# A change to a kernel

A Trainium2 kernel in raw Bass. Each change is traced through the code before it is run; then its result is given, and at the end why.

## The inputs

The reference program's inputs, by name, type and shape:

~~~text
x: float32 [32, 32, 128]
itok_B_0_7: int32 [32]
itok_B_6_14: int32 [32]
itok_B_0_15: int32 [32]
itok_B_0_2: int32 [32]
L0_cond_Wi: float32 [8, 128, 512]
L0_cond_bi: float32 [8, 512]
L0_cond_Wo: float32 [8, 512, 128]
L0_cond_bo: float32 [8, 128]
L0_cond_gamma: float32 [8, 128]
L0_cond_beta: float32 [8, 128]
L1_cond_ln_g: float32 [128]
L1_cond_ln_b: float32 [128]
L1_cond_subj_emb: float32 [32, 64]
L1_cond_hyp_w1: float32 [64, 128]
L1_cond_hyp_b1: float32 [128]
L1_cond_hyp_w2: float32 [128, 128]
L1_cond_hyp_b2: float32 [128]
L1_cond_sty_w1: float32 [128, 64]
L1_cond_sty_b1: float32 [64]
L1_cond_sty_w2: float32 [64, 256]
L1_cond_sty_b2: float32 [256]
L1_cond_router_w: float32 [128, 8]
L1_cond_exp_w1: float32 [8, 128, 512]
L1_cond_exp_b1: float32 [8, 512]
L1_cond_exp_w2: float32 [8, 512, 128]
L1_cond_exp_b2: float32 [8, 128]
L2_cond_down_W: float32 [32, 128]
L2_cond_down_b: float32 [32]
L2_cond_up_W: float32 [128, 32]
L2_cond_up_b: float32 [128]
L2_cond_expert_W: float32 [16, 32, 32]
L2_cond_expert_b: float32 [16, 32]
L2_cond_domain_emb: float32 [16, 32]
L2_cond_ln_gamma: float32 [128]
L2_cond_ln_beta: float32 [128]
L3_cond_w1_nr: float32 [128, 128]
L3_cond_b1_nr: float32 [128]
L3_cond_w2_nr: float32 [128, 128]
L3_cond_b2_nr: float32 [128]
L3_cond_w1_tsr: float32 [128, 128]
L3_cond_b1_tsr: float32 [128]
L3_cond_w2_tsr: float32 [128, 128]
L3_cond_b2_tsr: float32 [128]
L3_cond_w1_sr: float32 [128, 256]
L3_cond_b1_sr: float32 [256]
L3_cond_w2_sr: float32 [256, 128]
L3_cond_b2_sr: float32 [128]
L3_cond_w3_sr: float32 [128, 128]
L3_cond_b3_sr: float32 [128]
L3_cond_gamma: float32 [128]
L3_cond_beta: float32 [128]
~~~

## The kernel

This version passes the check below. Parts that the changes do not touch are left out, as marked.

~~~python
import concourse.bass as bass
from concourse import mybir
from contextlib import ExitStack
F32 = mybir.dt.float32
F32R = mybir.dt.float32r
BF16 = mybir.dt.bfloat16
I32 = mybir.dt.int32
U32 = mybir.dt.uint32
ALU = mybir.AluOpType
ACT = mybir.ActivationFunctionType
AX = mybir.AxisListType
P = 128
D = 128
B, S = 32, 32
NTOK = B * S
GRP = P // S
NG = NTOK // P
NH = 2
GH = NG // NH
BH = B // NH
T = NTOK // NH
FF = 512
NF = FF // P
E0, E1, NSUBJ = 8, 8, 32
# ... lines 25 to 30 stand in the diff
PT = PG * P
NE = NH * E1
NU = 3
NR = 3
# ... lines 35 to 39 left out
NCOL = C_EB1 + E1 * NF
# ... lines 41 to 50 left out
NROW = 1152
RW = 8 * NROW // P
def build_program(nc, in_x_nat, in_x_t, in_ids_row, in_ids_all, in_ids_j, in_cols, in_mats, in_rows,
                  in_bcast, in_l2tab, in_wi, in_wo, in_w1, out):
    ctx = ExitStack()
    with ctx:
        def sb(name, shape, dt=F32):
            return ctx.enter_context(nc.sbuf_tensor(name, shape, dt))
        def sem(name):
            return ctx.enter_context(nc.semaphore(name))
        x_nat = sb("x_nat", [P, NG, D])
        x_t = sb("x_t", [P, NTOK])
        ids_row = sb("ids_row", [1, B], I32)
        ids_all = sb("ids_all", [P, 4, B], I32)
        ids_f = sb("ids_f", [P, 4, B])
        ids_j = sb("ids_j", [P, NG], I32)
# ... lines 67 to 70 left out
        rows_q = sb("rows_q", [P, 3, RW], BF16)
        rows3 = sb("rows3", [96, NROW], BF16)
        w1_hi = sb("w1_hi", [P, E1, FF], F32R)
        w1_lo = sb("w1_lo", [P, E1, FF], F32R)
        w2_hi = sb("w2_hi", [P, E1, FF], F32R)
        w2_lo = sb("w2_lo", [P, E1, FF], F32R)
        wi_all = sb("wi_all", [P, E0, FF])
        wi_sel0 = sb("wi_sel0", [P, GRP, FF])
        wo_sel0 = sb("wo_sel0", [P, GRP, FF])
        oh0 = sb("oh0", [96, NTOK], BF16)
        ohc = x_t[0:96, 0:NTOK // 2].bitcast(BF16)
# ... lines 82 to 85 left out
        iota8 = sb("iota8", [P, E1], I32)
# ... lines 87 to 96 left out
        with nc.sbuf_tensor("wi_sel1", [P, GRP, FF], F32) as wi_sel1, \
                nc.sbuf_tensor("wo_sel1", [P, GRP, FF], F32) as wo_sel1:
            pass
        hid_hi0 = sb("hid_hi0", [P, NF, T], F32R)
# ... lines 101 to 116 stand in the diff
        h0t = sb("h0t", [P, 2, FF])
        res0 = sb("res0", [P, 2, D])
        y0 = sb("y0", [P, 2, D])
        stat0 = sb("stat0", [P, 2, 6])
# ... lines 121 to 127 left out
        hn = sb("hn", [P, T])
        cen = h2 = hn
        tsum = sb("tsum", [P, 2, PS])
        tmean = sb("tmean", [P, 2, PS])
        sq = z1[:, :, :].rearrange("p g d -> p (g d)")
# ... lines 133 to 138 stand in the diff
        top = sb("top", [P, GH, 8])
        topi = sb("topi", [P, GH, 8], U32)
        topf = sb("topf", [P, GH, 8])
        dif = sb("dif", [P, GH])
        ratio = sb("ratio", [P, GH])
        wtop = sb("wtop", [P, 3, GH])
        eq1 = sb("eq1", [P, GH, E1])
        eq2 = sb("eq2", [P, GH, E1])
        combf = sb("combf", [P, GH, E1])
        comb4 = sb("comb4", [P, GH, P])
        part = sb("part", [P, GH, E1], BF16)
        comb3_t = sb("comb3_t", [96, NH, T], BF16)
        comb_t = sq
        sel8 = sb("sel8", [96, E1], BF16)
        gb = sb("gb", [P, 2, T])
        gated = sb("gated", [P, 2, T])
        acc = sb("acc", [P, NH, T])
        r1 = sb("r1", [P, NR, T])
        l2g = sb("l2g", [P, NG, A2 + 2])
        l2i_f = sb("l2i_f", [P, NG])
        l2i = sb("l2i", [P, NG], I32)
        l2b = sb("l2b", [P, NG])
        old = wi_all[:, :, :].rearrange("p e n -> p (e n)")
        old_wi = wi_sel0[:, :, :].rearrange("p j n -> p (j n)")
        old_wo = wo_sel0[:, :, :].rearrange("p j n -> p (j n)")
        def groups(ap):
            return ap.rearrange("p (g d) -> p g d", d=D)
        bd_h = groups(old[:, 0:2 * T])
        bd_w = groups(old[:, 2 * T:4 * T])
        x3 = groups(old[:, 4 * T:6 * T])
        tt = old[:, 6 * T:7 * T]
        zz = groups(old[:, 7 * T:8 * T])
        a_l3 = old_wi.rearrange("p (k t) -> p k t", k=4)
        a_sr2 = old_wo[:, 0:T]
        mats_l3 = old_wo[:, T:T + NMAT - MAT_EARLY]
# ... lines 174 to 202 left out
        ld_idrow = sem("ld_idrow")
        ld_ids = sem("ld_ids")
        ld_idj = sem("ld_idj")
        ld_mats = sem("ld_mats")
# ... lines 207 to 218 stand in the diff
        const_dve = sem("const_dve")
        const_pool = sem("const_pool")
        rows_split = sem("rows_split")
        oh_ready = sem("oh_ready")
        ohc_ready = sem("ohc_ready")
        cmask_ready = sem("cmask_ready")
        l2i_ready = sem("l2i_ready")
        bd_zero = sem("bd_zero")
        bd_ready = sem("bd_ready")
        sty_mm = sem("sty_mm")
# ... lines 229 to 235 stand in the diff
        h0t_done = sem("h0t_done")
        dn0_done = sem("dn0_done")
        var0_ready = sem("var0_ready")
        rs0_ready = sem("rs0_ready")
# ... lines 240 to 259 left out
        w_hi = sem("w_hi")
        w_lo_pool = sem("w_lo_pool")
        w_lo_dve = sem("w_lo_dve")
# ... lines 263 to 296 left out
        def wait_r1_used(eng, u):
            n, f = u // NF, u % NF
            if f == NF - 1:
                eng.wait_ge(lo_pool, 2 * n + 2)
            elif f % 2 == 0:
                eng.wait_ge(lo_dve, 2 * n + f // 2 + 1)
            else:
                eng.wait_ge(lo_pool, 2 * n + 1)
        def wait_hidden_free(eng, n):
            if n == 0:
                eng.wait_ge(up0_done, GH)
# ... lines 308 to 317 stand in the diff
        @block.sync
        def _(sp):
# ... lines 320 to 326 stand in the diff
                def fetch(g, src, dst, done):
                    for j in range(GRP):
                        b = GRP * g + j
# ... lines 330 to 366 stand in the diff
            for c in range(NH):
                sp.wait_ge(y_ready, c + 1)
                sp.dma_start(out[:, c * GH:(c + 1) * GH, :], zz).then_inc(st_out, 16)
            sp.wait_ge(st_out, 16 * NH)
        @block.tensor
        def _(pe):
            ident = mat("ident")
            def style():
                pe.wait_ge(ld_mats, 16)
                pe.wait_ge(oh_ready, 1)
                pe.matmul(S0[0:64, 0:B], mat("subj", NSUBJ), ohs[:], start=True, stop=True).then_inc(sty_mm, 1)
                pe.wait_ge(sty_ev, 1)
                pe.matmul(S1[:, 0:B], mat("hyp_w1", 64), se_t[:], start=True, stop=True).then_inc(sty_mm, 1)
                pe.wait_ge(sty_ev, 2)
                pe.matmul(S0[:, 0:B], mat("hyp_w2"), hy1[:], start=True, stop=True).then_inc(sty_mm, 1)
                pe.wait_ge(sty_ev, 3)
                pe.matmul(S1[0:64, 0:B], mat("sty_w1"), hy2[:], start=True, stop=True).then_inc(sty_mm, 1)
                pe.wait_ge(sty_ev, 4)
                w = mat("sty_w2", 64)
                pe.matmul(S0[:, 0:B], w[:, 0:D], st1[:], start=True, stop=True).then_inc(sty_mm, 1)
                pe.matmul(S1[:, 0:B], w[:, D:2 * D], st1[:], start=True, stop=True).then_inc(sty_mm, 1)
            def l0_up(g):
# ... lines 389 to 402 stand in the diff
                    pe.wait_ge(gelu0_done, g - 1)
                bank = bank_up(g)
                pe.matmul(bank, oh0[:, P * g:P * g + P], rows3[:, R_BI:R_BI + FF], start=True, stop=False,
                          skip_group_check=True)
                for j in range(GRP):
                    mm = pe.matmul(bank[S * j:S * j + S, :], x_t[:, P * g + S * j:P * g + S * j + S],
                                   wi_sel(g)[:, j, :], start=False, stop=True, skip_group_check=True)
                mm.then_inc(up0_done, 1)
            def l0_turn(g):
                pe.wait_ge(gelu0_done, g + 1)
                if g >= GH:
                    pe.wait_ge(h0t_done, g)
                elif g >= 2:
                    pe.wait_ge(h0t_done, g - 1)
                for f in range(NF):
                    mm = pe.transpose(bank_tr(g)[:, P * f:P * f + P], h0[:, g % 2, P * f:P * f + P], ident)
                mm.then_inc(tr0_done, 1)
            def l0_down(g):
                pe.wait_ge(h0t_done, g + 1)
                if g >= GH:
# ... lines 423 to 429 stand in the diff
                for f in range(NF):
                    for j in range(GRP):
                        mm = pe.matmul(bank[S * j:S * j + S, 0:D],
                                       h0t[:, g % 2, P * f + S * j:P * f + S * j + S],
                                       wo_sel(g)[:, j, P * f:P * f + P], start=False,
                                       stop=f == NF - 1, skip_group_check=True)
                mm.then_inc(dn0_done, 1)
            def z_turn(q):
                pe.wait_ge(z1_ready, PG * (q + 1))
                for i in range(PG * (q % 2), PG * (q % 2) + PG):
                    mm = pe.transpose(bank_z(q)[:, P * i:P * i + P], z1[:, i, :], ident)
                mm.then_inc(zt_done, 1)
            def route(c):
                pe.wait_ge(h2_ready, 2 * c + 2)
                for i in range(GH):
                    mm = pe.matmul(bank_route(c)[:, E1 * i:E1 * i + E1], h2[:, P * i:P * i + P], mat("router"),
                                   start=True, stop=True)
                mm.then_inc(route_mm, 1)
# ... lines 448 to 452 left out
            def acc_start(c):
                pe.wait_ge(combt_ready, c + 1)
                pe.matmul(bank_route(c), mat("exp_b2", E1, 96), comb_t[96:96 + E1, :], start=True, stop=False,
                          skip_group_check=True)
                for i in range(GH):
                    mm = pe.matmul(bank_route(c)[:, P * i:P * i + P], x1[:, GH * c + i, :], ident, start=False, stop=True,
                                   skip_group_check=True)
                mm.then_inc(acc_mm, 1)
            def l1_up(n):
# ... lines 462 to 468 stand in the diff
                for f in range(NF):
                    u = NF * n + f
                    if u >= NU:
                        pe.wait_ge(relu_done, u - NU + 1)
                        if (u - NU) % NF == NF - 1:
                            pe.wait_ge(hi_act, (u - NU) // NF + 1)
                    whi, wlo = w1_hi[:, e, P * f:P * f + P], w1_lo[:, e, P * f:P * f + P]
                    pe.matmul(bank_u(u), whi, hi, start=True, stop=False)
                    pe.matmul(bank_u(u), whi, lo, start=False, stop=False)
                    pe.matmul(bank_u(u), wlo, hi, start=False, stop=True).then_inc(up1_done, 1)
            def l1_weight(n):
                c, e = n // E1, n % E1
                if n == 0:
                    pe.wait_ge(oh_ready, 2)
                if n:
                    pe.wait_ge(gb_ready, n)
                pe.matmul(GB_BANK, sel8[:, e:e + 1].broadcast_to([96, P]), comb3_t[:, c, :], start=True,
                          stop=True).then_inc(gb_mm, 1)
# ... lines 487 to 493 stand in the diff
                pe.wait_ge(lo_pool, 2 * (n + 1))
                if n >= 1:
                    pe.wait_ge(gated_ready, n)
                for f in range(NF):
                    hi, lo = hid_hi[n % 2][:, f, :], hid_lo[n % 2][:, f, :]
                    whi, wlo = w2_hi[:, e, P * f:P * f + P], w2_lo[:, e, P * f:P * f + P]
# ... lines 500 to 503 left out
            def l2_down(c):
                pe.wait_ge(acc_done, E1 * (c + 1))
                xv = acc[:, c, :].rearrange("p (g j s) -> p g j s", g=GH, j=GRP)
                for j in range(GRP):
# ... lines 508 to 518 left out
            def l2_residual(c):
                for i in range(GH):
                    t = slice(P * i, P * i + P)
                    pe.matmul(B2[:, t], oh0[:, t], rows3[:, R_UB:R_UB + D], start=i == 0, stop=False,
# ... lines 523 to 547 left out
            def l3_out(c):
# ... lines 549 to 551 left out
                for part_, buf, w, need in ((0, None, None, 0), (1, a_l3[:, 2, :], "w2_tsr", 1),
# ... lines 553 to 557 left out
                    for i in range(GH):
                        o = B0[:, P * i:P * i + P]
                        g = GH * c + i
                        if part_ == 0:
                            pe.matmul(o, ohc[:, P * g:P * g + P], rows3[:, R_B3:R_B3 + D], start=i == 0,
# ... lines 563 to 567 left out
            def side(k):
                if k == 2:
                    l0_up(GH + 2)
                if k == 3:
                    l0_turn(GH + 2)
                if k == 4:
                    l0_up(GH + 3)
                    l0_down(GH + 2)
                if k == 5:
                    l0_turn(GH + 3)
                if k == 6:
                    l0_down(GH + 3)
                if k == 8:
                    z_turn(2)
                if k == 10:
                    z_turn(3)
                if k == 12:
                    route(1)
# ... lines 586 to 604 left out
                if k == 26:
                    l3_b(0)
                if k == 28:
                    l3_out(0)
# ... lines 609 to 629 stand in the diff
                l1_up(n)
                l1_weight(n - 1)
                side(2 * n)
                l1_down(n - 1)
# ... lines 634 to 646 left out
        def _(act):
            seq = [0]
            def link(ins):
                seq[0] += 1
                ins.then_inc(act_seq, 1)
                act.wait_ge(act_seq, seq[0])
            def style():
                act.wait_ge(ld_ids, 32)
                act.wait_ge(sty_mm, 1)
                nc.scalar.copy(se_t[:], S0[0:64, 0:B]).then_inc(sty_ev, 1)
                act.wait_ge(sty_mm, 2)
                nc.scalar.activation(hy1[:], S1[:, 0:B], ACT.Relu, bias=col(C_HB1)).then_inc(sty_ev, 1)
                act.wait_ge(sty_mm, 3)
                nc.scalar.activation(hy2[:], S0[:, 0:B], ACT.Identity, bias=col(C_HB2)).then_inc(sty_ev, 1)
                act.wait_ge(sty_mm, 4)
                nc.scalar.activation(st1[:], S1[0:64, 0:B], ACT.Relu, bias=col(C_SB1, 64)).then_inc(sty_ev, 1)
                act.wait_ge(sty_mm, 6)
                link(nc.scalar.activation(gam_raw[:], S0[:, 0:B], ACT.Identity, bias=col(C_SB2G)))
                nc.scalar.activation(bet_s[:], S1[:, 0:B], ACT.Identity, bias=col(C_SB2B)).then_inc(sty_act, 1)
                link(nc.scalar.activation(gam_abs[:], gam_raw[:], ACT.Abs))
                link(nc.scalar.activation(gam_exp[:], gam_abs[:], ACT.Exp, scale=-1.0))
                nc.scalar.activation(gam_log[:], gam_exp[:], ACT.Ln, bias=1.0).then_inc(sty_act, 1)
            def gelu0(g):
                act.wait_ge(up0_done, g + 1)
                if g >= 2:
                    act.wait_ge(tr0_done, g - 1)
                nc.scalar.activation(h0[:, g % 2, :], bank_up(g), ACT.Gelu).then_inc(gelu0_done, 1)
            def hidden_t(g):
                act.wait_ge(tr0_done, g + 1)
# ... lines 676 to 693 stand in the diff
                nc.scalar.copy(w2_hi[:, e, :], w_raw(e, 1)).then_inc(w_hi, 1)
            def ln_affine(q):
                act.wait_ge(zt_done, q + 1)
                if q >= 2:
                    act.wait_ge(route_mm, 1)
                    act.wait_ge(h2s_ready, 2)
                t = slice(PT * (q % 2), PT * (q % 2) + PT)
                nc.scalar.activation(hn[:, t], bank_z(q)[:, t], ACT.Identity, bias=col(C_LNB),
                                     scale=col(C_LNG)).then_inc(hn_ready, 1)
            def square(q):
                act.wait_ge(cen_ready, q + 1)
                if q >= 2:
                    act.wait_ge(acc_mm, 1)
                t = slice(PT * (q % 2), PT * (q % 2) + PT)
                nc.scalar.activation(sq[:, t], cen[:, t], ACT.Square).then_inc(sq_ready, 1)
            def acc_copy(c):
                act.wait_ge(acc_mm, c + 1)
                nc.scalar.copy(acc[:, c, :], bank_route(c)).then_inc(acc_ready, 1)
            def relu(n):
                e = n % E1
                for f in range(NF):
                    u = NF * n + f
                    act.wait_ge(up1_done, u + 1)
                    if u >= NR:
                        wait_r1_used(act, u - NR)
                    c = C_EB1 + NF * e + f
                    nc.scalar.activation(r1[:, u % NR, :], bank_u(u), ACT.Relu, bias=col(c)).then_inc(relu_done, 1)
                wait_hidden_free(act, n)
                nc.scalar.activation(hid_hi[n % 2][:, NF - 1, :], bank_u(u), ACT.Relu, bias=col(c)).then_inc(hi_act, 1)
            def weight_copy(n):
# ... lines 724 to 726 left out
                nc.scalar.copy(gb[:, n % 2, :], GB_BANK).then_inc(gb_ready, 1)
# ... lines 728 to 732 left out
            def x3t_copy(c):
# ... lines 734 to 736 left out
                nc.scalar.copy(tt, B1).then_inc(x3t_ready, 1)
# ... lines 738 to 747 left out
            def side(k):
                if k in (2, 4):
                    gelu0(GH + 1 + k // 2)
                if k in (3, 5):
                    hidden_t(GH + 1 + k // 2)
                if k in (8, 10):
                    ln_affine(k // 2 - 2)
                    square(k // 2 - 2)
                if k == 15:
                    acc_copy(1)
# ... lines 758 to 764 left out
                if k == 25:
                    l3_gelu(0, 2)
                    l3_gelu(0, 3)
                if k == 26:
# ... lines 769 to 807 stand in the diff
                side(2 * n)
                side(2 * n + 1)
            weight_copy(NE - 1)
            l2_gelu(1)
# ... lines 812 to 816 left out
        def _(dve):
            V = nc.vector
            seq = [0]
            def link(ins):
                seq[0] += 1
                ins.then_inc(dve_seq, 1)
# ... lines 823 to 825 left out
            def tables():
                V.memset(euler[:], EULER)
                V.memset(half_exp[:], HALF_EXP)
                V.memset(rows3[:], 0.0).then_inc(const_dve, 1)
                dve.wait_ge(ld_rows, 16)
                link(V.tensor_copy(rows_q[:, 0, :], rows_p[:]))
                link(V.tensor_tensor(rows_p[:], rows_p[:], rows_q[:, 0, :], ALU.subtract))
                link(V.tensor_copy(rows_q[:, 1, :], rows_p[:]))
                V.tensor_tensor(rows_q[:, 2, :], rows_p[:], rows_q[:, 1, :], ALU.subtract).then_inc(rows_split, 1)
# ... lines 835 to 847 left out
            def style():
                dve.wait_ge(sty_act, 2)
                link(V.scalar_tensor_tensor(gam_s[:], gam_raw[:], 0.0, gam_log[:], ALU.max, ALU.add))
                link(V.tensor_scalar(gam_s[:], gam_s[:], 1e-8, None, ALU.add))
            def cond_rows():
                dve.wait_ge(up0_done, NG)
                V.tensor_scalar(ohc.rearrange("p (b s) -> p b s", s=S), by_seq(ids_f[0:96, 3, :], B),
                                col(C_P32, 96), None, ALU.is_equal).then_inc(ohc_ready, 1)
            def l2_tables():
                dve.wait_ge(ld_l2, 16 * NG)
                dve.wait_ge(bd_zero, 2)
                for j in range(GRP):
                    rows = slice(A2 * j, A2 * j + A2)
                    V.tensor_copy(bd_w[rows, :, A2 * j:A2 * j + A2], l2g[rows, :, 0:A2])
                V.tensor_tensor(l2b[:], l2g[:, :, A2], l2g[:, :, A2 + 1], ALU.add).then_inc(bd_ready, 1)
            def pick_wi(g):
                if g >= 2:
                    dve.wait_ge(up0_done, g - 1)
# ... lines 866 to 872 stand in the diff
                    ins = V.tensor_copy(wi_sel(g)[:, j:j + 1, :], wi_all[:, bass.ds(e, 1), :])
                ins.then_inc(pick_dve, 1)
            def l0_sum(g):
                dve.wait_ge(dn0_done, g + 1)
                if g == 0:
                    dve.wait_ge(ld_xn, 16)
                i = g % 2
                link(V.tensor_tensor(res0[:, i, :], bank_sm(g)[:, 0:D], x_nat[:, g, :], ALU.add))
                link(V.bn_stats(stat0[:, i, :], res0[:, i, :]))
                if g >= 2:
                    dve.wait_ge(rs0_ready, g - 1)
                V.bn_aggr(mv0[:, i, :], stat0[:, i, :]).then_inc(var0_ready, 1)
            def l0_norm(g):
                i = g % 2
                dve.wait_ge(rs0_ready, g + 1)
                link(V.tensor_scalar(y0[:, i, :], res0[:, i, :], mv0[:, i, 0:1], rs0[:, i, 1:2], ALU.subtract, ALU.mult))
                link(V.tensor_tensor(y0[:, i, :], y0[:, i, :], bank_sm(g)[:, D:2 * D], ALU.mult))
                V.tensor_tensor(x1[:, g, :], y0[:, i, :], bank_sm(g)[:, 2 * D:3 * D], ALU.add).then_inc(x1_ready, 1)
                dve.wait_ge(x1_ready, g + 1)
                link(V.bn_stats(stat1[:, i, :], x1[:, g, :]))
                if g >= 2:
                    dve.wait_ge(rs1_ready, g - 1)
                V.bn_aggr(mv1[:, i, :], stat1[:, i, :]).then_inc(var1_ready, 1)
            def l1_ln(g):
                i = g % 2
                dve.wait_ge(rs1_ready, g + 1)
                if g == GH:
                    dve.wait_ge(acc_mm, 1)
# ... lines 901 to 909 stand in the diff
                dve.wait_ge(hn_ready, q + 1)
                link(V.tensor_reduce(tsum[:, i, :], hv, AX.X, ALU.add))
                link(V.tensor_scalar(tmean[:, i, :], tsum[:, i, :], 1.0 / S, None, ALU.mult))
                V.tensor_tensor(hv, hv, by_seq(tmean[:, i, :], PS), ALU.subtract).then_inc(cen_ready, 1)
            def time_norm_b(q):
                i = q % 2
                dve.wait_ge(sq_ready, q + 1)
# ... lines 917 to 922 stand in the diff
                seqs = slice(PS * q, PS * q + PS)
                h2v = h2[:, t].rearrange("p (b s) -> p b s", s=S)
                link(V.tensor_tensor(tscale[:, i, :], trs[:, i, 1, :], gam_s[:, seqs], ALU.mult))
# ... lines 926 to 929 left out
                V.tensor_tensor(h2_lo[:, c, t], h2[:, t], h2_hi[:, c, t].bitcast(F32), ALU.subtract).then_inc(h2s_ready, 1)
            def top2(c):
                dve.wait_ge(route_mm, c + 1)
                link(V.tensor_copy(logit[:], bank_route(c)[:, 0:GH * E1].rearrange("p (g e) -> p g e", e=E1)))
                for i in range(GH):
                    ins = V.max(top[:, i, :], logit[:, i, :])
                link(ins)
                V.tensor_tensor(dif[:], top[:, :, 1], top[:, :, 0], ALU.subtract).then_inc(dif_ready, 1)
                for i in range(GH):
                    ins = V.max_index(topi[:, i, :], top[:, i, :], logit[:, i, :])
                link(ins)
                link(V.tensor_copy(topf[:], topi[:]))
                ids = iota8[:].unsqueeze(1).broadcast_to([P, GH, E1])
                V.tensor_tensor(eq1[:], ids, topf[:, :, 0:1].broadcast_to([P, GH, E1]), ALU.is_equal)
                link(V.tensor_tensor(eq2[:], ids, topf[:, :, 1:2].broadcast_to([P, GH, E1]), ALU.is_equal))
            def combine(c):
                dve.wait_ge(ratio_ready, c + 1)
                def wide(ap):
                    return ap.unsqueeze(2).broadcast_to([P, GH, E1])
# ... lines 949 to 958 left out
                V.tensor_copy(comb4[:, :, 96:96 + E1], combf[:])
                link(V.tensor_copy(part[:], combf[:]))
                V.tensor_copy(comb4[:, :, 0:E1], part[:])
                link(V.tensor_tensor(combf[:], combf[:], part[:], ALU.subtract))
                link(V.tensor_copy(part[:], combf[:]))
                V.tensor_copy(comb4[:, :, 32:32 + E1], part[:])
                V.tensor_tensor(comb4[:, :, 64:64 + E1], combf[:], part[:], ALU.subtract).then_inc(comb_ready, 1)
# ... lines 966 to 971 left out
            def hid_split(n):
                wait_hidden_free(dve, n)
                for f in range(NF - 1):
# ... lines 975 to 977 left out
                    if f % 2 == 0:
                        dve.wait_ge(hi_dve, 3 * n + f + 1)
                        V.tensor_tensor(hid_lo[n % 2][:, f, :], r1[:, u % NR, :],
                                        hid_hi[n % 2][:, f, :].bitcast(F32), ALU.subtract).then_inc(lo_dve, 1)
# ... lines 982 to 987 left out
            def l2_block(c):
                dve.wait_ge(exp_mm, c + 1)
                gs = slice(GH * c, GH * c + GH)
                for j in range(GRP):
                    rows = slice(A2 * j, A2 * j + A2)
                    ins = V.tensor_tensor(bd_h[rows, gs, S * j:S * j + S],
                                          B1[rows, 0:P].rearrange("p (g s) -> p g s", s=S),
                                          by_seq(l2b[rows, gs], GH), ALU.add)
                ins.then_inc(bdh_ready, 1)
            def norm_stats(src, ready):
                for i in range(GH):
                    ins = V.bn_stats(stat2[:, i, :], src[:, i, :])
                link(ins)
                for i in range(GH):
                    ins = V.bn_aggr(mv2[:, i, :], stat2[:, i, :])
                ins.then_inc(ready, 1)
            def norm_apply(src, dst, gamma, beta, ready):
                for i in range(GH):
                    ins = V.tensor_scalar(zz[:, i, :], src[:, i, :], mv2[:, i, 0:1], rs2[:, 1, i:i + 1],
                                          ALU.subtract, ALU.mult)
                link(ins)
# ... lines 1009 to 1032 left out
            def side(k):
                if k == 2:
                    l1_ln(GH)
                    l1_ln(GH + 1)
                if k in (4, 6):
                    l0_sum(GH + k // 2)
                if k in (5, 7):
                    l0_norm(GH + k // 2)
                if k in (6, 8):
                    l1_ln(GH + k // 2 - 1)
# ... lines 1043 to 1053 left out
                if k == 12:
                    top2(1)
# ... lines 1056 to 1070 left out
                    mask(0, 2, l3b_act, 1, a_sr2, l3b_mask)
                if k == 28:
                    l3_sum(0)
                if k == 29:
# ... lines 1075 to 1112 stand in the diff
            for n in range(1, NE):
                hid_split(n)
                side(2 * n)
                gate(n - 1)
# ... lines 1117 to 1127 left out
        def _(pool):
            G = nc.gpsimd
            seq = [0]
            def link(ins):
                seq[0] += 1
                ins.then_inc(pool_seq, 1)
# ... lines 1134 to 1137 left out
            def rs_l0(g):
                i = g % 2
                pool.wait_ge(var0_ready, g + 1)
                inv_sqrt(mv0[:, i, 1:2], rs0[:, i, 0:1], rs0[:, i, 1:2], 1.0, 1e-12, rs0_ready)
            def rs_l1(g):
                i = g % 2
                pool.wait_ge(var1_ready, g + 1)
                inv_sqrt(mv1[:, i, 1:2], rs1[:, i, 0:1], rs1[:, i, 1:2], 1.0, 1e-5, rs1_ready)
            def rs_time(q):
                i = q % 2
                pool.wait_ge(tvar_ready, q + 1)
                inv_sqrt(tvar[:, i, :], trs[:, i, 0, :], trs[:, i, 1, :], 1.0 / S, 1e-8, trs_ready)
            def exp_dif(c):
                pool.wait_ge(dif_ready, c + 1)
                G.tensor_tensor(ratio[:], euler[:], dif[:], ALU.pow).then_inc(ratio_ready, 1)
            def split_w1(e):
                pool.wait_ge(w_hi, 2 * e + 1)
                G.tensor_tensor(w1_lo[:, e, :], w_raw(e, 0), w1_hi[:, e, :].bitcast(F32),
                                ALU.subtract).then_inc(w_lo_pool, 1)
            def hid_lo_half(n):
                wait_hidden_free(pool, n)
                for f in (1, 3):
# ... lines 1160 to 1164 left out
                    G.tensor_tensor(hid_lo[n % 2][:, f, :], r1[:, u % NR, :],
                                    hid_hi[n % 2][:, f, :].bitcast(F32), ALU.subtract).then_inc(lo_pool, 1)
            def add_gated(n):
                c = n // E1
# ... lines 1169 to 1181 left out
            def side(k):
                if k in (4, 6):
                    rs_l0(GH + k // 2)
                if k in (5, 7):
                    rs_l1(GH + k // 2)
                if k == 9:
                    pool.wait_ge(dn0_done, NG)
                    G.memset(bd_h, 0.0).then_inc(bd_zero, 1)
                    G.memset(bd_w, 0.0).then_inc(bd_zero, 1)
                if k in (9, 11):
                    rs_time((k - 5) // 2)
                if k == 12:
                    exp_dif(1)
# ... lines 1195 to 1199 left out
            G.iota(iota8[:], pattern=[[1, E1]], base=0, channel_multiplier=0).then_inc(const_pool, 1)
            G.memset(comb4[:], 0.0).then_inc(const_pool, 1)
            pool.wait_ge(l2i_ready, 1)
            for g in range(NG):
                G.indirect_dma_start(l2g[:, g, :], None, in_l2tab,
                                     bass.IndirectOffsetOnAxis(ap=l2i[:, g:g + 1], axis=0)).then_inc(ld_l2, 16)
            pool.wait_ge(const_dve, 1)
# ... lines 1207 to 1233 stand in the diff
                add_gated(n - 1)
                side(2 * n + 1)
            add_gated(NE - 1)
            rs_l2(1)
            rs_l3(1)
def lay_out(i, np):
    f4 = np.float32
    x = np.asarray(i["x"])
    ids = [np.asarray(i[k]).astype(np.int32, copy=False) for k in ("itok_B_0_7", "itok_B_6_14", "itok_B_0_15", "itok_B_0_2")]
# ... lines 1243 to 1257 left out
    put(C_DB, np.tile(i["L2_cond_down_b"], GRP))
    put(C_P32, np.tile(np.arange(32, dtype=f4), 4))
    cols[:, C_EB1:] = i["L1_cond_exp_b1"].reshape(E1 * NF, P).T
    mats = np.zeros((P, NMAT), f4)
    parts = dict(hyp_w1=i["L1_cond_hyp_w1"], hyp_w2=i["L1_cond_hyp_w2"], sty_w1=i["L1_cond_sty_w1"],
                 sty_w2=i["L1_cond_sty_w2"], subj=i["L1_cond_subj_emb"], router=i["L1_cond_router_w"],
                 ident=np.eye(P, dtype=f4), downT=i["L2_cond_down_W"].T,
                 upT=np.tile(i["L2_cond_up_W"].T, (GRP, 1)), exp_b2=i["L1_cond_exp_b2"],
# ... lines 1266 to 1274 left out
    rows[:, R_BI:R_BI + FF] = i["L0_cond_bi"]
# ... lines 1276 to 1293 left out
    return {
        "x_nat": x.reshape(NG, P, D).transpose(1, 0, 2),
        "x_t": x.reshape(NTOK, D).T,
        "ids_row": ids[0].reshape(1, B),
        "ids_all": np.broadcast_to(np.stack(ids)[None], (P, 4, B)),
        "ids_j": np.repeat(ids[2].reshape(NG, GRP).T, A2, axis=0),
# ... lines 1300 to 1308 left out
def kernel(**inputs):
# ... lines 1310 to 1320 left out
    out = nc.dram_tensor("out_dram", (P, NG, D), F32, kind="ExternalOutput").ap()
# ... lines 1322 to 1325 left out
~~~

## The check

Each version is built for the chip and then run in the instruction-level simulator with its race detector on. The run must end, and the outputs must be finite and agree with the reference within bounds. A version can fail by a data race, a semaphore race, a deadlock, NaN or inf, wrong values, a read of memory that it has not written, or a refusal by the build. The simulator fills memory that was never written with NaN and refuses most reads of bytes that still belong to an earlier tile.

## Change 1, to the kernel above

~~~diff
--- before.py
+++ after.py
@@ -25,6 +25,7 @@
 A2 = 32
 NCOND = 3
 NBLK = 18
+POOL_E = 4
 RAW = 4
 PG = 2
 PS = PG * GRP
@@ -101,16 +102,15 @@
         hid_lo0 = sb("hid_lo0", [P, NF, T], F32R)
         with nc.sbuf_tensor("w_raw", [P, RAW, 2 * FF], F32) as w_raw_ring:
             pass
+        with nc.sbuf_tensor("w_raw_low", [P, RAW // 2, 2 * FF], F32), \
+                nc.sbuf_tensor("wo_sel2", [P, GRP, FF], F32) as wo_sel2:
+            pass
         hid_hi = [hid_hi0, sb("hid_hi1", [P, NF, T], F32R)]
         hid_lo = [hid_lo0, sb("hid_lo1", [P, NF, T], F32R)]
         def wi_sel(g):
-            if g % 2 == 0:
-                return wi_sel0
-            return wi_sel1 if g < GH else wi_all[:, 0:GRP, :]
+            return (wi_sel0, wi_sel1, wi_sel0, wi_sel1, wi_all[:, 0:GRP, :], wi_sel0)[g if g < GH else GH + g % 2]
         def wo_sel(g):
-            if g % 2 == 0:
-                return wo_sel0
-            return wo_sel1 if g < GH else wi_all[:, GRP:2 * GRP, :]
+            return (wo_sel0, wo_sel1, wo_sel2, wo_sel3, wi_all[:, GRP:2 * GRP, :], wo_sel0)[g if g < GH else GH + g % 2]
         def w_raw(e, k):
             return w_raw_ring[:, e % RAW, k * FF:k * FF + FF]
         h0 = sb("h0", [P, 2, FF])
@@ -133,6 +133,8 @@
         tvar = sb("tvar", [P, 2, PS])
         trs = sb("trs", [P, 2, 2, PS])
         tscale = sb("tscale", [P, 2, PS])
+        with nc.sbuf_tensor("wo_sel3", [P, GRP, FF], F32) as wo_sel3:
+            pass
         h2_hi = sb("h2_hi", [P, NH, T], F32R)
         h2_lo = sb("h2_lo", [P, NH, T], F32R)
         logit = sb("logit", [P, GH, E1])
@@ -207,12 +209,12 @@
         ld_mats_l3 = sem("ld_mats_l3")
         ld_rows = sem("ld_rows")
         rows_spread = sem("rows_spread")
-        ld_xt = sem("ld_xt")
+        ld_xt = [sem("ld_xt_low"), sem("ld_xt_high")]
         ld_xn = sem("ld_xn")
         ld_bcast = sem("ld_bcast")
         ld_wi = sem("ld_wi")
-        ld_wip = [sem("ld_wip_even"), sem("ld_wip_odd")]
-        ld_wop = [sem("ld_wop_even"), sem("ld_wop_odd")]
+        ld_wip = {g: sem(f"ld_wip{g}") for g in range(GH, NG)}
+        ld_wop = [sem(f"ld_wop{g}") for g in range(NG)]
         ld_raw = [sem(f"ld_raw{e}") for e in range(RAW)]
         ld_l2 = sem("ld_l2")
         st_out = sem("st_out")
@@ -229,7 +231,6 @@
         sty_ev = sem("sty_ev")
         sty_act = sem("sty_act")
         pick_dve = sem("pick_dve")
-        pick_act = sem("pick_act")
         up0_done = sem("up0_done")
         gelu0_done = sem("gelu0_done")
         tr0_done = sem("tr0_done")
@@ -308,10 +309,12 @@
                 eng.wait_ge(dn0_done, GH)
             if n == 1:
                 eng.wait_ge(w_hi, 2 * E1)
-                eng.wait_ge(w_lo_pool, E1)
-                eng.wait_ge(w_lo_dve, E1)
+                eng.wait_ge(w_lo_pool, POOL_E)
+                eng.wait_ge(w_lo_dve, low_by_dve(E1 - 1))
             if n >= 2:
                 eng.wait_ge(dn1_done, n - 1)
+        def low_by_dve(e):
+            return e + 1 + max(0, e + 1 - POOL_E)
         def load_raw(eng, e):
             eng.dma_start(w_raw_ring[:, e % RAW, :], in_w1[:, e, :]).then_inc(ld_raw[e % RAW], 16)
         block = ctx.enter_context(nc.Block())
@@ -320,7 +323,7 @@
             sp.dma_start(ids_row[:], in_ids_row).then_inc(ld_idrow, 16)
             sp.dma_start(cols[:], in_cols).then_inc(ld_ids, 16)
             sp.dma_start(ids_all[:], in_ids_all).then_inc(ld_ids, 16)
-            sp.dma_start(x_t[:, 0:T], in_x_t[:, 0:T]).then_inc(ld_xt, 16)
+            sp.dma_start(x_t[:, 0:T], in_x_t[:, 0:T]).then_inc(ld_xt[0], 16)
             sp.dma_start(wi_all[:], in_wi).then_inc(ld_wi, 16)
             sp.wait_ge(ld_idrow, 16)
             with sp.register("sp_expert") as reg:
@@ -330,37 +333,36 @@
                         sp.reg_load(reg, ids_row[0:1, b:b + 1])
                         e = sp.snap(reg, min_val=0, max_val=E0 - 1)
                         sp.dma_start(dst[:, j:j + 1, :], src[:, bass.ds(e, 1), :]).then_inc(done, 16)
+                sp.wait_ge(rows_split, 1)
+                sp.wait_ge(const_dve, 1)
+                for q in range(3):
+                    sp.dma_start(rows3[32 * q:32 * q + 8, :], rows_q[:, q, :]).then_inc(rows_spread, 16)
                 fetch(0, in_wo, wo_sel(0), ld_wop[0])
                 sp.dma_start(x_nat[:], in_x_nat).then_inc(ld_xn, 16)
-                fetch(1, in_wo, wo_sel(1), ld_wop[1])
+                for g in range(1, GH):
+                    fetch(g, in_wo, wo_sel(g), ld_wop[g])
                 load_raw(sp, 0)
                 load_raw(sp, 1)
-                sp.wait_ge(dn0_done, 1)
-                fetch(2, in_wo, wo_sel(2), ld_wop[0])
+                sp.dma_start(x_t[:, T:2 * T], in_x_t[:, T:2 * T]).then_inc(ld_xt[1], 16)
+                sp.wait_ge(pick_dve, GH)
+                fetch(GH, in_wi, wi_sel(GH), ld_wip[GH])
+                fetch(GH, in_wo, wo_sel(GH), ld_wop[GH])
+                sp.wait_ge(dn0_done, GH - 1)
                 load_raw(sp, 2)
-                sp.wait_ge(dn0_done, 2)
-                fetch(3, in_wo, wo_sel(3), ld_wop[1])
                 load_raw(sp, 3)
-                sp.dma_start(x_t[:, T:2 * T], in_x_t[:, T:2 * T]).then_inc(ld_xt, 16)
-                sp.wait_ge(up0_done, GH - 1)
-                fetch(GH, in_wi, wi_sel(GH), ld_wip[0])
-                sp.wait_ge(dn0_done, GH - 1)
-                fetch(GH, in_wo, wo_sel(GH), ld_wop[0])
+                fetch(GH + 1, in_wi, wi_sel(GH + 1), ld_wip[GH + 1])
                 for e in range(RAW, E1):
                     sp.wait_ge(w_hi, 2 * (e - RAW + 1))
                     sp.wait_ge(w_lo_pool, e - RAW + 1)
-                    sp.wait_ge(w_lo_dve, e - RAW + 1)
+                    sp.wait_ge(w_lo_dve, low_by_dve(e - RAW))
                     load_raw(sp, e)
                     if e == RAW + 1:
-                        sp.wait_ge(pick_dve, GH)
-                        sp.wait_ge(pick_act, GH)
-                        fetch(GH + 1, in_wi, wi_sel(GH + 1), ld_wip[1])
-                        fetch(GH + 1, in_wo, wo_sel(GH + 1), ld_wop[1])
+                        fetch(GH + 1, in_wo, wo_sel(GH + 1), ld_wop[GH + 1])
                 for g in range(GH + 2, NG):
                     sp.wait_ge(up0_done, g - 1)
-                    fetch(g, in_wi, wi_sel(g), ld_wip[g % 2])
+                    fetch(g, in_wi, wi_sel(g), ld_wip[g])
                     sp.wait_ge(dn0_done, g - 1)
-                    fetch(g, in_wo, wo_sel(g), ld_wop[g % 2])
+                    fetch(g, in_wo, wo_sel(g), ld_wop[g])
             sp.wait_ge(dn0_done, NG)
             sp.dma_start(mats_l3, in_mats[:, MAT_EARLY:NMAT]).then_inc(ld_mats_l3, 16)
             sp.dma_start(bcast[:], in_bcast).then_inc(ld_bcast, 16)
@@ -389,14 +391,13 @@
                 if g == 0:
                     pe.wait_ge(rows_spread, 48)
                     pe.wait_ge(oh_ready, 2)
-                    pe.wait_ge(ld_xt, 16)
+                    pe.wait_ge(ld_xt[0], 16)
                 if g == GH:
-                    pe.wait_ge(ld_xt, 32)
+                    pe.wait_ge(ld_xt[1], 16)
                 if g < GH:
                     pe.wait_ge(pick_dve, g + 1)
-                    pe.wait_ge(pick_act, g + 1)
                 else:
-                    pe.wait_ge(ld_wip[g % 2], 16 * GRP * ((g - GH) // 2 + 1))
+                    pe.wait_ge(ld_wip[g], 16 * GRP)
                 if g >= GH:
                     pe.wait_ge(gelu0_done, g)
                 elif g >= 2:
@@ -423,7 +424,7 @@
                     pe.wait_ge(x1_ready, g)
                 elif g >= 2:
                     pe.wait_ge(x1_ready, g - 1)
-                pe.wait_ge(ld_wop[g % 2], 16 * GRP * (g // 2 + 1))
+                pe.wait_ge(ld_wop[g], 16 * GRP)
                 bank = bank_sm(g)
                 pe.matmul(bank[:, 0:3 * D], oh0[:, P * g:P * g + P], rows3[:, R_BO:R_BO + 3 * D], start=True,
                           stop=False, skip_group_check=True)
@@ -462,7 +463,10 @@
                 c, e = n // E1, n % E1
                 if c == 0:
                     pe.wait_ge(w_hi, 2 * (e + 1))
-                    pe.wait_ge(w_lo_pool, e + 1)
+                    if e < POOL_E:
+                        pe.wait_ge(w_lo_pool, e + 1)
+                    else:
+                        pe.wait_ge(w_lo_dve, low_by_dve(e) - 1)
                 if e == 0:
                     pe.wait_ge(h2s_ready, 2 * c + 2)
                 hi, lo = h2_hi[:, c, :], h2_lo[:, c, :]
@@ -487,7 +491,7 @@
             def l1_down(n):
                 e = n % E1
                 if n < E1:
-                    pe.wait_ge(w_lo_dve, e + 1)
+                    pe.wait_ge(w_lo_dve, low_by_dve(e))
                 pe.wait_ge(hi_dve, 3 * (n + 1))
                 pe.wait_ge(hi_act, n + 1)
                 pe.wait_ge(lo_dve, 2 * (n + 1))
@@ -609,21 +613,21 @@
             style()
             l0_up(0)
             l0_up(1)
-            for g in range(GH - 1):
+            for g in range(GH):
                 l0_turn(g)
-                l0_up(g + 2)
+                if g + 2 < GH:
+                    l0_up(g + 2)
                 l0_down(g)
-            l0_turn(GH - 1)
-            l0_down(GH - 1)
+            l0_up(GH)
             z_turn(0)
             l0_turn(GH)
+            z_turn(1)
             l0_down(GH)
             l0_up(GH + 1)
-            z_turn(1)
+            route(0)
             l0_turn(GH + 1)
-            route(0)
+            l1_up(0)
             l0_down(GH + 1)
-            l1_up(0)
             comb_turn(0)
             acc_start(0)
             for n in range(1, NE):
@@ -676,18 +680,6 @@
                 if g >= 2:
                     act.wait_ge(dn0_done, g - 1)
                 nc.scalar.copy(h0t[:, g % 2, :], bank_tr(g)).then_inc(h0t_done, 1)
-            def pick_wi(g):
-                if g >= 2:
-                    act.wait_ge(up0_done, g - 1)
-                if g == 0:
-                    act.wait_ge(ld_idrow, 16)
-                    act.wait_ge(ld_wi, 16)
-                for j in (2, 3):
-                    b = GRP * g + j
-                    act.reg_load(reg, ids_row[0:1, b:b + 1])
-                    e = act.snap(reg, min_val=0, max_val=E0 - 1)
-                    ins = nc.scalar.copy(wi_sel(g)[:, j:j + 1, :], wi_all[:, bass.ds(e, 1), :])
-                ins.then_inc(pick_act, 1)
             def split_hi(e):
                 act.wait_ge(ld_raw[e % RAW], 16 * (e // RAW + 1))
                 nc.scalar.copy(w1_hi[:, e, :], w_raw(e, 0)).then_inc(w_hi, 1)
@@ -769,39 +761,32 @@
                     l3_gelu2(0)
             act.dma_start(mats[:, 0:MAT_EARLY], in_mats[:, 0:MAT_EARLY]).then_inc(ld_mats, 16)
             act.dma_start(rows_p[:], in_rows).then_inc(ld_rows, 16)
-            act.wait_ge(rows_split, 1)
-            act.wait_ge(const_dve, 1)
-            for q in range(3):
-                act.dma_start(rows3[32 * q:32 * q + 8, :], rows_q[:, q, :]).then_inc(rows_spread, 16)
-            with act.register("act_expert") as reg:
-                style()
-                pick_wi(0)
-                pick_wi(1)
-                gelu0(0)
-                gelu0(1)
-                for g in range(GH - 2):
-                    hidden_t(g)
-                    pick_wi(g + 2)
-                    gelu0(g + 2)
-                    split_hi(g)
+            style()
+            gelu0(0)
+            gelu0(1)
+            for g in range(GH - 2):
+                hidden_t(g)
+                gelu0(g + 2)
+            split_hi(0)
             hidden_t(GH - 2)
-            gelu0(GH)
-            split_hi(2)
+            split_hi(1)
             hidden_t(GH - 1)
             ln_affine(0)
-            split_hi(3)
+            gelu0(GH)
             square(0)
             hidden_t(GH)
+            ln_affine(1)
+            split_hi(2)
+            square(1)
             gelu0(GH + 1)
+            split_hi(3)
+            hidden_t(GH + 1)
             split_hi(4)
-            ln_affine(1)
-            hidden_t(GH + 1)
-            square(1)
+            relu(0)
             split_hi(5)
-            relu(0)
+            acc_copy(0)
             split_hi(6)
             split_hi(7)
-            acc_copy(0)
             for n in range(1, NE):
                 relu(n)
                 weight_copy(n - 1)
@@ -866,7 +851,7 @@
                 if g == 0:
                     dve.wait_ge(ld_idrow, 16)
                     dve.wait_ge(ld_wi, 16)
-                for j in (0, 1):
+                for j in range(GRP):
                     b = GRP * g + j
                     dve.reg_load(reg, ids_row[0:1, b:b + 1])
                     e = dve.snap(reg, min_val=0, max_val=E0 - 1)
@@ -901,9 +886,10 @@
                 V.tensor_scalar(z1[:, g % GH, :], x1[:, g, :], mv1[:, i, 0:1], rs1[:, i, 1:2], ALU.subtract,
                                 ALU.mult).then_inc(z1_ready, 1)
             def split_lo(e):
-                dve.wait_ge(w_hi, 2 * e + 2)
-                V.tensor_tensor(w2_lo[:, e, :], w_raw(e, 1), w2_hi[:, e, :].bitcast(F32),
-                                ALU.subtract).then_inc(w_lo_dve, 1)
+                for k in (1,) if e < POOL_E else (0, 1):
+                    dve.wait_ge(w_hi, 2 * e + k + 1)
+                    V.tensor_tensor((w1_lo, w2_lo)[k][:, e, :], w_raw(e, k),
+                                    (w1_hi, w2_hi)[k][:, e, :].bitcast(F32), ALU.subtract).then_inc(w_lo_dve, 1)
             def time_norm_a(q):
                 i = q % 2
                 hv = hn[:, PT * i:PT * i + PT].rearrange("p (b s) -> p b s", s=S)
@@ -917,6 +903,8 @@
                 V.tensor_reduce(tvar[:, i, :], sq[:, PT * i:PT * i + PT].rearrange("p (b s) -> p b s", s=S), AX.X,
                                 ALU.add).then_inc(tvar_ready, 1)
             def time_norm_c(q):
+                if q == 0:
+                    dve.wait_ge(dn0_done, GH)
                 i, c = q % 2, q // 2
                 t = slice(PT * i, PT * i + PT)
                 dve.wait_ge(trs_ready, q + 1)
@@ -1075,38 +1063,38 @@
                     l3_norm(0)
             with dve.register("dve_expert") as reg:
                 tables()
-                pick_wi(0)
-                style()
-                pick_wi(1)
                 for g in range(GH):
-                    if g + 2 < GH:
-                        pick_wi(g + 2)
-                    l0_sum(g)
-                    if g >= 1:
-                        l0_norm(g - 1)
-                    if g >= 2:
-                        l1_ln(g - 2)
-                        split_lo(g - 2)
+                    pick_wi(g)
+            style()
+            for g in range(GH):
+                l0_sum(g)
+                if g >= 1:
+                    l0_norm(g - 1)
+                if g >= 2:
+                    l1_ln(g - 2)
+                if g == GH - 2:
+                    split_lo(0)
             l0_norm(GH - 1)
             time_norm_a(0)
             l1_ln(GH - 2)
             l1_ln(GH - 1)
             time_norm_b(0)
-            split_lo(2)
-            l0_sum(GH)
+            split_lo(1)
             time_norm_a(1)
-            l0_norm(GH)
             time_norm_b(1)
             time_norm_c(0)
+            l0_sum(GH)
             time_norm_c(1)
+            l0_norm(GH)
+            split_lo(2)
+            top2(0)
             split_lo(3)
-            split_lo(4)
-            top2(0)
-            split_lo(5)
             combine(0)
             hid_split(0)
             comb_copy(0)
+            split_lo(4)
             l0_sum(GH + 1)
+            split_lo(5)
             l0_norm(GH + 1)
             split_lo(6)
             split_lo(7)
@@ -1207,27 +1195,23 @@
             rs_l0(0)
             rs_l0(1)
             rs_l1(0)
-            split_w1(0)
             rs_l0(2)
             rs_l1(1)
-            split_w1(1)
+            split_w1(0)
             rs_l0(3)
             rs_l1(2)
             rs_l1(3)
+            split_w1(1)
+            rs_time(0)
+            rs_time(1)
+            rs_l0(GH)
+            rs_l1(GH)
             split_w1(2)
-            rs_time(0)
-            rs_l0(GH)
+            exp_dif(0)
             split_w1(3)
-            rs_time(1)
-            rs_l1(GH)
-            split_w1(4)
-            split_w1(5)
-            exp_dif(0)
             hid_lo_half(0)
             rs_l0(GH + 1)
             rs_l1(GH + 1)
-            split_w1(6)
-            split_w1(7)
             for n in range(1, NE):
                 hid_lo_half(n)
                 side(2 * n)
~~~

### Trace

1. Hunks in order.
- `POOL_E = 4`: w1_lo of experts 0..3 on Pool, 4..7 on DVE.
- Buffers: `wo_sel2` aliases the `w_raw` ring after a `RAW // 2` pad (slots 2, 3); `wo_sel3` is allocated and released before `h2_hi`. `wi_sel`/`wo_sel` are remapped.
- Semaphores: `ld_xt` splits in two, `ld_wip` and `ld_wop` become one per group, `pick_act` goes.
- `wait_hidden_free` at n == 1, and `low_by_dve`.
- SP: takes over the rows3 spread; fetch order changes.
- PE: `l0_up`, `l0_down`, `l1_up` and `l1_down` waits; main order.
- ACT: picks removed; order changes.
- DVE: picks all four j, `split_lo` does both halves, `time_norm_c` gains `dn0_done >= GH`; order changes.
- Pool: order changes, splits 4..7 dropped.

2. Sizes. NG = 8, GH = 4, T = 512, FF = 512. A `[P, GRP, FF]` f32 tile takes 8192 B per partition. The ring is 4 × 1024 × 4 = 16384 B, and the pad 2 × 4096 = 8192 B, so `wo_sel2` covers exactly slots 2 and 3. `h2_hi` and `h2_lo` are 2 × 512 × 4 = 4096 B each, so `wo_sel3` covers both, 8192 B, provided they follow at the same base. They are the next two tensors, and nothing permanent grows.

3. `wo_sel2` against the ring. SP fetches wo(2) before `load_raw(sp, 2)`. The latter stands after `sp.wait_ge(dn0_done, GH - 1)` = 3, which means downs 0, 1, 2 are complete. The last reader of `wo_sel2` is down 2, which itself waited on all of `ld_wop[2]`. Closed. `load_raw` 0 and 1 use the low half, disjoint.

4. `wo_sel3` against `h2_hi`/`h2_lo`. The reader is down 3, so `dn0_done >= 4` is needed before the first write. The writer is `time_norm_c(0)`, which now begins `dve.wait_ge(dn0_done, GH)`. Does the wait cover `time_norm_c(1)`? It follows on DVE. `h2` itself aliases `hn`, not this pair. Closed.

5. `wi_sel1` and `wo_sel1` alias the region from `hid_hi0` on: 16384 B over `hid_hi0` (4 × 512 × 4 = 8192) and `hid_lo0`. Writers to hidden 0 wait `up0_done >= GH` and `dn0_done >= GH` through `wait_hidden_free(n == 0)`. Group 5 formerly used `wi_all`; now index 4 + 5 % 2 = 5 gives `wi_sel0`, `wo_sel0`. Groups 4 and 6 use `wi_all[0:4]` and `[4:8]`; 5 and 7 use sel0.

6. wi fetches. fetch(4, wi) writes `wi_all` after `pick_dve >= 4`. Each pick's increment rides on the copy of its last j; earlier copies are on the same in-order DVE, and picks 0..3 all read `wi_all` before that. The earlier copies of a pick lack their own increment, but the old form also incremented only on the last of two; consecutive Vector instructions drain, per the Trainium skill's Vector page, though the skill denies that a drain gives data visibility for same-engine reads. Do the matmuls then see j = 0..2? The engine queue is strict FIFO and the increment fires on completion of the last copy; reads of `wi_all` by earlier copies end before the last completes. Closed by that wait.

7. fetch(5, wo) writes `wo_sel0`, last read by down 0; covered. Group 6: `up0_done >= 5` frees `wi_all` low from up 4, `dn0_done >= 5` frees the upper half. Group 7: `up0_done >= 6` is up 5 and `dn0_done >= 6` is down 5. Closed. Each per-group semaphore reaches 64 = 16·GRP once, so no cross-fill.

8. Picks. Pick 2 writes `wi_sel0` after `up0_done >= 1`, pick 3 writes `wi_sel1` after 2. DVE runs all picks before `style()` and `l0_sum(0)`. Does up 0 or 1 depend on DVE's later work? Up 0 waits `rows_spread`, `oh_ready >= 2`, `ld_xt[0]`, `pick_dve >= 1`. PE `style()` comes first and waits `sty_ev` from ACT, whose `style` needs only PE and loads. `sty_act` is consumed by DVE later. `oh_ready` comes from `tables()`, partly unprinted, before the picks as before. Up 2 needs `gelu0_done >= 1` and turn 0. No cycle.

9. rows3 spread on SP. Before it SP waits only `ld_idrow`, then `rows_split` and `const_dve`; these come from DVE `tables()`, fed by `rows_p`, which ACT loads. SP's earlier loads (`ids_all`, `cols`) are already issued. The writer remains ordered after the rows3 memset. Pool's printed `const_dve` wait is untouched.

10. `low_by_dve(e)` = e+1 + max(0, e−3): e=0..3 give 1..4, e=4 gives 6, 7 gives 12. `split_lo(4)` emits w1_lo as 5 and w2_lo as 6. `l1_up(4)` waits 5, `l1_down(4)` 6; 7: 11 and 12. `wait_hidden_free(1)` uses 12 and Pool 4. SP ring: e=4..7 wait w_hi 2,4,6,8, `w_lo_pool` 1..4, DVE 1..4. Exact. `w1_lo` is F32R with FP32 inputs, the form `w2_lo` had on DVE.

11. Ring deadlock check. `load_raw(4)` needs splits 0: ACT `split_hi(0)` after gelu0(3), DVE `split_lo(0)` after sum 2, Pool `split_w1(0)`. SP holds `load_raw` 2 and 3 until `dn0_done >= 3`; ACT's `split_hi(2)` comes after `ln_affine(1)`. Fetch(5, wi) before load 4 needs nothing else. load 5 needs split 1; fetch(5, wo) then follows. load 6 needs split 2: DVE `split_lo(2)` after `l0_norm(4)`, ACT after `hidden_t(4)`. Neither needs group 5. load 7 needs split 3: Pool `split_w1(3)` follows `exp_dif(0)`, which needs DVE `top2(0)`, hence `route(0)`.

12. PE: up4, z0, turn4, z1, down4, up5, route(0), turn5, l1_up(0), down5. ACT: ln_affine(0), gelu4, square0, hidden_t4, ln_affine1, split2, square1, gelu5, split3, hidden_t5, split4, relu0. DVE: norm3, time_a0, ln2, ln3, time_b0, split1, time_a1, b1, c0, sum4, c1, norm4, split2, top2, split3, combine, hid_split0, comb_copy, split4, sum5.
- up4 needs `gelu0_done >= 4`: ACT gelu3 precedes. z0 needs `z1_ready >= 2`: ln 0 and 1 are in the loop at g = 2, 3. turn4 needs `h0t_done >= 4` and gelu4.
- time_a0 is issued before ln2, and z1 needs ln3. ACT's square0 needs time_a0. Order holds.
- z1 after turn4: ln_affine1 stands after hidden_t4. time_a1 waits on it; no sum4 stands ahead of it.
- c0 needs `rs_time(0)` on Pool: queued after `split_w1(1)`, whose w_hi ≥ 3 comes from ACT `split_hi(1)` before hidden_t(3). Pool's `rs_l1(3)` needs var1 of ln-free `l0_norm(3)`, present.
- down4 needs `x1_ready >= 4`. sum4 is met; Pool rs_l0(4), rs_l1(4) follow rs_time(1).

13. Is gelu5 before split3 safe? up5 needs fetch(5, wi), which precedes load 4, and gelu4. gelu5 waits `tr0_done >= 4`. route(0) needs h2_ready 2 from c1. up5 precedes route on PE, no DVE dependence. turn5: gelu5, h0t ≥ 5 by hidden_t4. hidden_t5 needs `dn0_done >= 4`. l1_up(0): w_hi 2, Pool 1, h2s 2; its units reach u = 3, needing `relu_done >= 1`.

14. relu0 on ACT stands after `split_hi(4)`, which needs load 4: w_lo_pool 1, DVE 1. Met. relu's u = 3 needs `wait_r1_used(0)`: lo_dve ≥ 1 from hid_split(0). On DVE, before that are split3 and combine(0). split3 needs w_hi 8, ACT split3 ahead of relu. combine needs exp_dif, before `split_w1(3)` on Pool. hid_lo_half(0) follows. No cycle.

15. down5 needs `x1_ready >= 5` and wo(5), fetched after load 5, which needs split 1. ACT `split_hi(5)` after relu0 needs it too. `acc_copy(0)` waits acc_start(0), after comb_turn(0), after down5. comb_copy(0) on DVE needs comb_turn(0), unprinted, hence down5, hence `l0_norm(4)`: earlier. down5 does not need DVE sum5 first. ACT split6 needs load 6: pool ≥ 3, DVE ≥ 3. Met.

16. `z1` reuse: printed `l1_ln(GH)` waits `acc_mm >= 1` in side(2). PSUM overlap among `bank_tr`, `bank_z`, `bank_sm`, `bank_route`, `bank_u` is the open place: the assignments are left out. turn4 now precedes `z_turn(1)`, up5 precedes route(0), turn5 precedes l1_up(0); the old order had l1_up after down5.17. Those bank questions against printed waits. Transpose 4 cannot share `bank_z(0)` safely in either version, since it follows z0 with no wait on `ln_affine(0)`. z1 into the z bank is held by `z1_ready >= 4`: DVE's l1_ln(3) follows time_a0, which waits `hn_ready >= 1`, so the read of z0 is over. The late up, transpose and sum banks already run beside `bank_u` in `side`. Whether `bank_route(0)` differs from `bank_up(5)` is in left-out lines: route(0) may now precede gelu5, and no printed wait orders them if they share. That stays unknown, not a finding.

18. Small reuse. `rs0`, `mv0`, `res0`: sum4 follows norm3 and norm2; sum5 follows norm4. `rs1`: Pool rs_l1(4) follows norm4's bn_aggr, after ln2 read `rs1[0]`. `h0t`, `h0` waits are unchanged. `square(1)` overwrites z1 groups 2, 3 after `zt_done >= 2`, through `ln_affine(1)`. `hid_hi1`/`hid_lo1` lie over the ring, guarded by 16, 4 and 12 in step 10.

19. Weighing. No printed line yields a certain fault. The riskiest new access is `wo_sel3` under `h2_hi`/`h2_lo`, closed by `dve.wait_ge(dn0_done, GH)`; next, `wo_sel2` under ring slots 2 and 3, closed by `sp.wait_ge(dn0_done, GH - 1)`. The residual risk is a PSUM bank shared across the reordered PE steps. The forecast is that the version passes.

Verdict before the run: it passes the check (chance of passing: 77 in 100).

### Result

The version passed the check.

## Why change 1 passed

A near version failed with a semaphore race:

~~~text
SemaphoreRace: SP (I-194) increments semaphore 107:ld_xt from 16 to 32 and is not ordered after PE (I-500)'s wait for it >= 16, which can be met by SP (I-55) (incremented it to 16) and also by this update: on hardware the wait may pass after either.
~~~

From that version to this one (the hunks that bear on the fault; 2 others are left out):

~~~diff
--- before.py
+++ after.py
@@ -210,10 +210,10 @@
         ld_rows = sem("ld_rows")
         rows_spread = sem("rows_spread")
-        ld_xt = sem("ld_xt")
+        ld_xt = [sem("ld_xt_low"), sem("ld_xt_high")]
         ld_xn = sem("ld_xn")
         ld_bcast = sem("ld_bcast")
         ld_wi = sem("ld_wi")
-        ld_wip = [sem("ld_wip_even"), sem("ld_wip_odd")]
-        ld_wop = [sem(f"ld_wop{k}") for k in range(GH)]
+        ld_wip = {g: sem(f"ld_wip{g}") for g in range(GH, NG)}
+        ld_wop = [sem(f"ld_wop{g}") for g in range(NG)]
         ld_raw = [sem(f"ld_raw{e}") for e in range(RAW)]
         ld_l2 = sem("ld_l2")
@@ -324,5 +324,5 @@
             sp.dma_start(cols[:], in_cols).then_inc(ld_ids, 16)
             sp.dma_start(ids_all[:], in_ids_all).then_inc(ld_ids, 16)
-            sp.dma_start(x_t[:, 0:T], in_x_t[:, 0:T]).then_inc(ld_xt, 16)
+            sp.dma_start(x_t[:, 0:T], in_x_t[:, 0:T]).then_inc(ld_xt[0], 16)
             sp.dma_start(wi_all[:], in_wi).then_inc(ld_wi, 16)
             sp.wait_ge(ld_idrow, 16)
@@ -344,12 +344,12 @@
                 load_raw(sp, 0)
                 load_raw(sp, 1)
-                sp.dma_start(x_t[:, T:2 * T], in_x_t[:, T:2 * T]).then_inc(ld_xt, 16)
+                sp.dma_start(x_t[:, T:2 * T], in_x_t[:, T:2 * T]).then_inc(ld_xt[1], 16)
                 sp.wait_ge(pick_dve, GH)
-                fetch(GH, in_wi, wi_sel(GH), ld_wip[0])
-                fetch(GH, in_wo, wo_sel(GH), ld_wop[0])
+                fetch(GH, in_wi, wi_sel(GH), ld_wip[GH])
+                fetch(GH, in_wo, wo_sel(GH), ld_wop[GH])
                 sp.wait_ge(dn0_done, GH - 1)
                 load_raw(sp, 2)
                 load_raw(sp, 3)
-                fetch(GH + 1, in_wi, wi_sel(GH + 1), ld_wip[1])
+                fetch(GH + 1, in_wi, wi_sel(GH + 1), ld_wip[GH + 1])
                 for e in range(RAW, E1):
                     sp.wait_ge(w_hi, 2 * (e - RAW + 1))
@@ -392,11 +392,11 @@
                     pe.wait_ge(rows_spread, 48)
                     pe.wait_ge(oh_ready, 2)
-                    pe.wait_ge(ld_xt, 16)
+                    pe.wait_ge(ld_xt[0], 16)
                 if g == GH:
-                    pe.wait_ge(ld_xt, 32)
+                    pe.wait_ge(ld_xt[1], 16)
                 if g < GH:
                     pe.wait_ge(pick_dve, g + 1)
                 else:
-                    pe.wait_ge(ld_wip[g % 2], 16 * GRP * ((g - GH) // 2 + 1))
+                    pe.wait_ge(ld_wip[g], 16 * GRP)
                 if g >= GH:
                     pe.wait_ge(gelu0_done, g)
~~~

The easiest place to break was the early load of the upper half of `x_t`. In the passing kernel before the change, it followed `sp.wait_ge(dn0_done, 2)`. By then PE had passed `pe.wait_ge(ld_xt, 16)` in `l0_up(0)`, so one semaphore could count 16, then 32.

The change issues that load after `load_raw(sp, 1)`. The SP lines printed ahead of it wait on `ld_idrow`, `rows_split` and `const_dve`, and none of these follows PE's wait or the first load's increment.

The near version kept one `ld_xt`. The message reports that the update from 16 to 32 by SP (I-194) is not ordered after PE (I-500)'s wait for 16, and that either load's update can meet that wait. The rule comes from the message. The Trainium skill's DMA page gives the hardware ground: two DMAs in flight on one semaphore can fill a count before the first has landed.

Here `ld_xt = [sem("ld_xt_low"), sem("ld_xt_high")]` gives each load its own count, with `ld_xt[0]` awaited at g == 0 and `ld_xt[1]` at g == GH.

The near version's `ld_wop[0]` had a similar gap. `pick_dve` at GH requires only `up0_done >= 2`, while PE's wait for 64 comes later, in `l0_down(0)`. A race there is likely (not run). One semaphore per group removes it.

The trace in hindsight. The forecast was right, but no step decided the `ld_xt` risk: step 1 lists the split and nothing tests it. Step 7 closes the same hazard for the per-group semaphores (64, once each).

Step 16 is false: "turn4 now precedes `z_turn(1)`, up5 precedes route(0), turn5 precedes l1_up(0)". All three orders held before. What moved is z1 ahead of down4 and up5, route(0) ahead of turn5, l1_up(0) ahead of down5, and up4 behind down3.

Step 17 is false: "in either version, since it follows z0 with no wait on `ln_affine(0)`". Here turn4 waits `gelu0_done >= 5`, and gelu4 follows `ln_affine(0)` on in-order ACT.

Steps 16 and 17 rest on left-out bank lines. The pass settles their open doubt for the simulator only.

To carry over. When a DMA load moves earlier past a wait, check whether an earlier load shares its semaphore and whether the second increment is still ordered after the consumer's lower-count wait or after the earlier load's increment; if after neither, give each load its own semaphore, add a wait that orders them, or make the consumer wait for the total, as PE waits for 48 on `rows_spread`.
